# A change to a kernel

A Trainium2 kernel in raw Bass for eight cores. Each change is traced through the code before it is run; then its result is given, and at the end why.

## The inputs

From the reference program:

~~~python
kernel_name = 'mk_seq_preln_d1_jaxref_2048_32a997'
def setup_inputs(seed: int = 0):
    np.random.seed(seed)
    _w = jnp.asarray
    def _L0_attn_setup():
        import jax, jax.numpy as jnp
        import numpy as np
        D_MODEL = 2048
        D_INNER = 4096
        LN_EPS = 1e-05
        key = jax.random.key(seed)
        k1, k2, k3, k4 = jax.random.split(key, 4)
        B, S = (2, 4096)
        x = jax.random.normal(k1, (B, S, D_MODEL), dtype=jnp.float32)
        gamma = jnp.ones((D_MODEL,), dtype=jnp.float32)
        beta = jnp.zeros((D_MODEL,), dtype=jnp.float32)
        W_in = jax.random.normal(k2, (2 * D_INNER, D_MODEL), dtype=jnp.float32) * 0.02
        W_out = jax.random.normal(k3, (D_MODEL, D_INNER), dtype=jnp.float32) * 0.02
        dt_min, dt_max = (0.001, 0.1)
        dt = jax.random.uniform(k4, (D_INNER,), dtype=jnp.float32) * (dt_max - dt_min) + dt_min
        return {'x': x, 'gamma': gamma, 'beta': beta, 'W_in': W_in, 'W_out': W_out, 'dt': dt}
    _L0_attn_in = _L0_attn_setup()
    def _L0_ffn_setup():
        import jax, jax.numpy as jnp
        import numpy as np
        DIM = 2048
        HID = 5632
        ZERO_POINT = 128.0
        def _qlinear(x, wq, scale):
            W = (wq.astype(jnp.float32) - ZERO_POINT) * scale[:, None]
            return jnp.einsum('bsd,hd->bsh', x, W)
        key = jax.random.key(seed)
        ks = jax.random.split(key, 7)
        B, S = (4, 2048)
        sg = jax.random.uniform(ks[1], (HID,)) * (0.02 / np.sqrt(DIM)) + 0.0001
        su = jax.random.uniform(ks[3], (HID,)) * (0.02 / np.sqrt(DIM)) + 0.0001
        sd = jax.random.uniform(ks[5], (DIM,)) * (0.02 / np.sqrt(HID)) + 0.0001
        return {'x': jax.random.normal(ks[0], (B, S, DIM), dtype=jnp.float32), 'wq_gate': jax.random.randint(ks[2], (HID, DIM), 0, 256, dtype=jnp.int32), 's_gate': sg, 'wq_up': jax.random.randint(ks[4], (HID, DIM), 0, 256, dtype=jnp.int32), 's_up': su, 'wq_down': jax.random.randint(ks[6], (DIM, HID), 0, 256, dtype=jnp.int32), 's_down': sd}
    _L0_ffn_in = _L0_ffn_setup()
    _d = {
        "L0_attn_x": _L0_attn_in["x"],
        "L0_attn_gamma": _L0_attn_in["gamma"],
        "L0_attn_beta": _L0_attn_in["beta"],
        "L0_attn_W_in": _L0_attn_in["W_in"],
        "L0_attn_W_out": _L0_attn_in["W_out"],
        "L0_attn_dt": _L0_attn_in["dt"],
        "L0_ffn_wq_gate": _L0_ffn_in["wq_gate"],
        "L0_ffn_s_gate": _L0_ffn_in["s_gate"],
        "L0_ffn_wq_up": _L0_ffn_in["wq_up"],
        "L0_ffn_s_up": _L0_ffn_in["s_up"],
        "L0_ffn_wq_down": _L0_ffn_in["wq_down"],
        "L0_ffn_s_down": _L0_ffn_in["s_down"],
    }
    _x0 = _d["L0_attn_x"]
    _d["L0_attn_x"] = jax.random.normal(jax.random.fold_in(jax.random.key(seed), 1), (4, 8192, 2048), dtype=_x0.dtype)
    del _x0
    return _d
~~~

## The kernel

This version passes the check below. Parts that the changes do not touch are left out, as marked.

~~~python
import math
import numpy as np
import concourse.bass as bass
import concourse.mybir as mybir
from concourse.bass_utils import run_bass_kernel_spmd
from concourse.alu_op_type import AluOpType as OP
F32 = mybir.dt.float32
BF16 = mybir.dt.bfloat16
I32 = mybir.dt.int32
AF = mybir.ActivationFunctionType
AX = mybir.AxisListType.X
NCORES = 8
TPC = 4096
T = 1024
HT = 512
NS = TPC // T
D = 2048
ND = 16
NZ = 32
H = 5632
NH = 44
EPS = 1e-5
# ... lines 23 to 27 left out
NDP = ND // 2
MMT = 0.2155
# ... lines 30 to 34 left out
    def op(self, eng, key, fn, waits=(), lab=None, sem=None):
        self.n += 1
        self.q[eng].append((key, self.n, fn, tuple(waits), lab, sem))
# ... lines 38 to 59 left out
        for key, n, fn, waits, lab, sem in self.q[eng]:
# ... lines 61 to 75 left out
def build_program():
    nc = bass.Bass("TRN2", target_bir_lowering=False, dynamic_dma_scratch_size=4096)
    x_in = nc.dram_tensor("x", [NS, ND, 128, T], F32, kind="ExternalInput")
    xr_in = nc.dram_tensor("xr", [NS, 8, 128, D], F32, kind="ExternalInput")
    idm_in = nc.dram_tensor("idm", [128, 128], F32, kind="ExternalInput")
    out_hbm = nc.dram_tensor("out", [NS, ND, 128, T], F32, kind="ExternalOutput")
    winT = nc.dram_tensor("winT", [2 * NZ, 128, D], F32, kind="ExternalInput")
    woutT = nc.dram_tensor("woutT", [2 * ND, 128, D], F32, kind="ExternalInput")
    wqg = nc.dram_tensor("wqg", [NH, 128, D], I32, kind="ExternalInput")
    wqu = nc.dram_tensor("wqu", [NH, 128, D], I32, kind="ExternalInput")
    wqd = nc.dram_tensor("wqd", [4 * ND, 128, 11 * 128], I32, kind="ExternalInput")
    sg_in = nc.dram_tensor("sgc", [128, NH], F32, kind="ExternalInput")
    su_in = nc.dram_tensor("suc", [128, NH], F32, kind="ExternalInput")
    sd_in = nc.dram_tensor("sdc", [128, ND], F32, kind="ExternalInput")
    gc_in = nc.dram_tensor("gcc", [128, ND], F32, kind="ExternalInput")
    bc_in = nc.dram_tensor("bcc", [128, ND], F32, kind="ExternalInput")
    dtc_in = nc.dram_tensor("dtc", [128, NZ], F32, kind="ExternalInput")
    win_s = nc.dram_tensor("win_s", [2 * NZ, 128, D], BF16, kind="Internal")
    wout_s = nc.dram_tensor("wout_s", [2 * ND, 128, D], BF16, kind="Internal")
    wgu_s = nc.dram_tensor("wgu_s", [NP2, 7, 128, D], BF16, kind="Internal")
# ... lines 96 to 102 stand in the diff
    P = Plan()
    import contextlib
    with contextlib.ExitStack() as st:
        def sb(name, shape, dt):
            return st.enter_context(nc.sbuf_tensor(name, shape, dt))
        ar = sb("ar", [128, 68480], BF16)
        wb = [sb(f"wb{i}", [128, D], BF16) for i in range(NWB)]
        xs = [sb(f"xs{i}", [128, T], F32) for i in range(NXS)]
        tbb = sb("tbb", [128, 2 * T], F32)
        tb = [tbb[:, 0:T], tbb[:, T:2 * T]]
        gs = [sb(f"gs{i}", [128, T], F32) for i in range(4)]
        mu = sb("mu", [128, T], F32)
        r1 = sb("r1", [128, T], F32)
        ac = sb("ac", [128, T], F32)
        mr = gs[3]
        ones = sb("ones", [128, 128], F32)
        m128 = sb("m128", [128, 1], F32)
        sgt = sb("sgt", [128, NH], F32)
        sut = sb("sut", [128, NH], F32)
        sdt = sb("sdt", [128, ND], F32)
        gct = sb("gct", [128, ND], F32)
        bct = sb("bct", [128, ND], F32)
        dtw = sb("dtw", [128, NZ], F32)
        sm = sb("sm", [128, 4], F32)
        idf = sb("idf", [128, 128], F32)
        cols = sb("cols", [128, 76], F32)
        pp = [st.enter_context(nc.psum_tensor(f"pp{i}", [128, T], F32)) for i in range(4)]
        xnT = ar[:, 0:ND * T]
        QB, AB, OB = ND * T, 28672, 61440
        def actv(h, lo=0, hi=T):
            return ar[:, AB + h * T + lo:AB + h * T + hi]
# ... lines 134 to 137 left out
        cm = [cols[:, 0:8], cols[:, 8:16]]
        cr = [cols[:, 16:24], cols[:, 24:32]]
        cv, cy, ct = cols[:, 32:40], cols[:, 40:48], cols[:, 48:56]
        vp = [cols[:, 56:64], cols[:, 64:72]]
        cp = cols[:, 72:76]
        xnat = [ar[:, AB + t * 4096:AB + (t + 1) * 4096].bitcast(F32) for t in range(8)]
        xnn = [x[:, :].bitcast(BF16) for x in (xs[0], xs[1], xs[2], xs[3], tb[0], tb[1], ac, r1)]
        idb = gs[3][:, 512:576].bitcast(BF16)
        dmb = [gs[3][:, 0:128], gs[3][:, 128:256]]
        bnb = gs[3][:, 256:280]
        mv = gs[3][:, 288:304]
        def xc(i, k):
            o = (k * 7 + i - 1) * HT
            return ar[:, o:o + HT]
        def xq(i):
            return tbb[:, (i - 1) * HT // 2:i * HT // 2].bitcast(BF16)
        def ax(i, j):
            o = AB + ((i - 1) * NJ + j) * HT
# ... lines 156 to 162 stand in the diff
                     + [f"xl{i}" for i in range(NXS)] + [f"xw{i}" for i in range(NXS)])
        sems = {n: st.enter_context(nc.semaphore("s_" + n)) for n in sem_names}
        P.op("pool", -1001, lambda E: E.dma_start(dtw[:, :], dtc_in[:, :]), lab="cdw", sem="cdw")
        consts = [(idf, idm_in), (gct, gc_in), (bct, bc_in), (sgt, sg_in), (sut, su_in), (sdt, sd_in)]
        for i, (t_, h_) in enumerate(consts):
            P.op("pool", -1000 + i, lambda E, t_=t_, h_=h_: E.dma_start(t_[:, :], h_[:, :]),
                 lab="cst" if i == len(consts) - 1 else None, sem="cst")
        P.op("dve", -1000, lambda E: E.memset(ones[:, :], 1.0 / D), lab="ones")
        P.op("dve", -999, lambda E: E.memset(m128[:, :], -128.0), lab="m128")
        P.op("act", -99, lambda E: E.activation(idb, idf[:, :], AF.Copy), ["cst"], "idb")
        dps = pp[0]
        P.op("dve", -54.45, lambda E: E.tensor_reduce(sm[:, 0:1], dtw[:, :], AX, OP.min), ["cdw"], "dtm0")
        P.op("pe", -54.4, lambda E: E.matmul(dps[0:1, 0:128], sm[:, 0:1], idf[:, :], start=True, stop=True), ["dtm0", "cst"], "dtrow")
        P.op("dve", -52.45, lambda E: E.tensor_reduce(sm[0:1, 2:3], dps[0:1, 0:128], AX, OP.min), ["dtrow"], "dtm1")
        P.op("pe", -52.4, lambda E: E.matmul(dps[:, 256:257], ones[0:1, :], sm[0:1, 2:3], start=True, stop=True), ["dtm1", "ones"], "dtall")
        P.op("dve", -51.4, lambda E: E.tensor_single_scalar(sm[:, 1:2], dps[:, 256:257], float(D), OP.mult), ["dtall"], "dtmin")
# ... lines 179 to 183 left out
        clock = {"t": 0.0, "u": 0}
        free = {}
# ... lines 186 to 195 left out
        def mm_unit(parts, moving, mwait):
            nk = sum(p[3] for p in parts)
            u, t0, t1 = unit(2 * nk * MMT)
            ps = pp[u % 4]
            t = t0
            done = 0
            for kind, idx, k0, n in parts:
                te = t + 2 * n * MMT
                g = slab_use({"win": win_s, "wout": wout_s}[kind][idx], D, [f"st:{kind}:{idx}"], t, te, f"su{len(slabs)}")
                for j in range(n):
                    for hf in range(2):
                        k = k0 + j
                        waits = [f"sl{g}"] if j == 0 and hf == 0 else []
                        if done == 0 and hf == 0 and u >= 4:
                            waits.append(free[u - 4])
# ... lines 211 to 213 left out
                        P.op("pe", t + (2 * j + hf) * MMT,
                             lambda E, ps=ps, hf=hf, g=g, j=j, k=k, a=done == 0, z=done == nk - 1: E.matmul(
# ... lines 216 to 224 left out
        def take_set():
# ... lines 226 to 229 left out
            return v, pp[v % 3], [free[max(u for u in free if u % 4 == v % 3)]]
        def release(u, lab):
            if phase["two"]:
                set_free[u] = [lab]
            else:
                free[u] = lab
        def pe_slot(dur):
            if phase["two"]:
                u, ps, w = take_set()
                t0 = clock["t"]
                clock["t"] = t0 + dur
            else:
# ... lines 242 to 255 stand in the diff
            P.op("act", t0 + .7, lambda E: E.activation(rows[0:n, :], ps[0:n, 0:128], AF.Copy), [f"pt{lab}"], f"pr{lab}")
            release(u, f"pr{lab}")
            P.op("pool", t0 + 1.2, lambda E: E.dma_start(dst, rows[0:n, :]), [f"pr{lab}"], f"vo{lab}", "vo")
            return t0 + 1.2
        def spread(lab, t, dst, src, sem, w):
            P.op("sp", t, lambda E: E.dma_start(dst[:, :], src.rearrange("a p -> (a p)").unsqueeze(0).broadcast_to([128, T])), w, lab, sem)
        jobs = []
        def stream(t, src, waits, use):
            jobs.append((t, len(jobs), src, waits, use))
        def place_streams():
            jobs.sort(key=lambda j: j[:2])
            freed = []
            for i, (t, _, src, waits, use) in enumerate(jobs):
                s = i % NXS
                tl = t - 25.0
                w = list(waits)
                if i >= NXS:
                    labs, tf = freed[i - NXS]
                    w += labs if isinstance(labs, list) else [labs]
                    tl = min(max(tl, tf + 0.001), t - .5)
                P.op("sp", tl, lambda E, s=s, src=src: E.dma_start(xs[s][:, :], src), w, f"x{i}", f"xl{s}")
                freed.append(use(i, s, f"x{i}", t))
        def newton(v, y, c, t, w, lab):
            yi = y.bitcast(I32)
            P.op("dve", t, lambda E: E.tensor_single_scalar(yi, v.bitcast(I32), 1, OP.logical_shift_right), w)
            P.op("dve", t + .01, lambda E: E.tensor_scalar(yi, yi, -1.0, float(MAGIC), OP.mult, OP.add))
            for i in range(3):
# ... lines 283 to 325 stand in the diff
            newton(vp[0][:, lo:hi], cy[:, lo:hi], c, t + .01, (), f"col{s}:{lo}")
            P.op("dve", later, lambda E: E.tensor_single_scalar(v, v, EPS, OP.add))
            newton(v, cr[s % 2][:, lo:hi], c, later + .01, (), None)
        def ln1_stats(s, t, dt):
            nm = cm[s % 2]
            for k in range(8):
                hold = {}
                def one(i, sl, ld, t_, k=k, hold=hold, h=0):
                    hold[h] = sl
                    c = 2 * (k % 2) + h
                    P.op("act", t_ + h * .1, lambda E: E.activation(xs[sl][:, :], xs[sl][:, :], AF.Identity, accum_out=cp[:, c:c + 1]),
                         [ld], f"ss{s}:{k}:{h}")
                    if h == 1:
                        P.op("dve", t_ + 3.0, lambda E: E.tensor_scalar(nm[:, k:k + 1], cp[:, c - 1:c], cp[:, c:c + 1], -1.0 / D,
                                                                      OP.add, OP.mult), [f"ss{s}:{k}:1"], f"nm{s}:{k}")
                        for g in range(2):
                            z = hold[g]
                            P.op("act", t_ + 6.0 + g * .1, lambda E, z=z, g=g: E.activation(
                                xs[z][:, :], xs[z][:, :], AF.Square, bias=nm[:, k:k + 1], accum_out=vp[g][:, k:k + 1]),
                                [f"nm{s}:{k}"], f"sv{s}:{k}:{g}")
                    return f"sv{s}:{k}:{h}", t_ + 6.2
                stream(t + k * dt - .001, xr_in[s, k, :, 0:T], ["T0"], one)
                stream(t + k * dt, xr_in[s, k, :, T:D], ["T0"], lambda i, sl, ld, t_, one=one: one(i, sl, ld, t_, h=1))
            t += 7 * dt + 9.0
            P.op("dve", t, lambda E: E.tensor_tensor(cv, vp[0], vp[1], OP.add), [f"sv{s}:7:1"])
            P.op("dve", t + .01, lambda E: E.tensor_single_scalar(cv, cv, 1.0 / D, OP.mult))
            ln1_columns(s, 0, 8, t + .02, (), t + 7.0)
        def ln1_gather(s, t):
            vc = tb[0][:, 0:32]
            nm, r = cm[s % 2], cr[s % 2]
# ... lines 356 to 362 stand in the diff
            def use(c):
                def f(i, sl, ld, t):
                    P.op("dve", t, lambda E: E.tensor_tensor(xs[sl][:, :], xs[sl][:, :], mu[:, :], OP.subtract), [ld, f"mu{s}"])
                    P.op("dve", t + .1, lambda E: E.tensor_tensor(xs[sl][:, :], xs[sl][:, :], r1[:, :], OP.mult), [f"r12{s}"], f"xm{s}:{c}")
                    P.op("act", t + 1, lambda E: E.activation(xnT[:, c * T:(c + 1) * T], xs[sl][:, :], AF.Identity,
                                                              scale=gct[:, c:c + 1], bias=bct[:, c:c + 1]),
                         [f"xm{s}:{c}", "cst"] + zdone, f"xn{s}:{c}")
                    return f"xn{s}:{c}", t + 1
                return f
            for c in range(ND):
                stream(t + c * dt, x_in[s, c], [], use(c))
        xp = [gs[0], gs[1]]
        xp_free = [[], []]
        def ln2_apply(s, t0, dt, zdone):
            for k in range(8):
                t = t0 + k * dt
                for i in range(2):
                    sl = i
                    c = k + 8 * i
# ... lines 382 to 388 stand in the diff
                x11, x12, x21, x22 = a[:, 0:HT], a[:, HT:T], b[:, 0:HT], b[:, HT:T]
                P.op("act", t + 2, lambda E, x=x11, k=k: E.activation(xc(2, k), x, AF.Copy), [f"xh{s}:{k}"] + zdone)
                P.op("act", t + 2.1, lambda E, x=x22, k=k: E.activation(xc(5, k), x, AF.Copy), [f"xh{s}:{k + 8}"], f"xa{s}:{k}")
                for n, (i, p, q, op_) in enumerate([(1, x11, x22, OP.add), (3, x12, x22, OP.subtract), (4, x21, x11, OP.subtract),
                                                    (6, x11, x12, OP.add), (7, x21, x22, OP.add)]):
                    P.op("dve", t + .5 + n * .01, lambda E, i=i, p=p, q=q, op_=op_, k=k: E.tensor_tensor(xc(i, k), p, q, op_),
                         zdone, f"xv{s}:{k}" if n == 4 else None)
                for i in range(2):
                    xp_free[i] = [f"xv{s}:{k}", f"xa{s}:{k}"]
        def ln2_keep(s, t0, dt):
            for k in range(8):
                t = t0 + k * dt
                hold = {}
                def first(i, sl, ld, t_, k=k, hold=hold):
                    hold["a"] = (sl, ld)
                    return [f"xv{s}:{k}", f"xa{s}:{k}"], t_ + .5 * dt
# ... lines 405 to 411 stand in the diff
                    x11, x12, x21, x22 = a[:, 0:HT], a[:, HT:T], b[:, 0:HT], b[:, HT:T]
                    kept = [f"xcw{s}:{k - 1}"] if k else []
                    P.op("act", t_ + .2 * dt, lambda E: E.activation(xq(2), x11, AF.Copy), [f"xh{s}:{k}"] + kept)
                    P.op("act", t_ + .23 * dt, lambda E: E.activation(xq(5), x22, AF.Copy), [f"xh{s}:{k + 8}"], f"xa{s}:{k}")
                    for n, (i, p, q, op_) in enumerate([(1, x11, x22, OP.add), (3, x12, x22, OP.subtract), (4, x21, x11, OP.subtract),
                                                        (6, x11, x12, OP.add), (7, x21, x22, OP.add)]):
                        P.op("dve", t_ + (.2 + n * .05) * dt, lambda E, i=i, p=p, q=q, op_=op_: E.tensor_tensor(xq(i), p, q, op_),
                             kept, f"xv{s}:{k}" if n == 4 else None)
                    P.op("pool", t_ + .5 * dt, lambda E: E.dma_start(xc_s[s, k], tbb[:, 0:7 * HT // 2].bitcast(BF16)),
                         [f"xv{s}:{k}", f"xa{s}:{k}"], f"xcw{s}:{k}", f"xv{k % 2}")
                    return [f"xv{s}:{k}", f"xa{s}:{k}"], t_ + .5 * dt
                stream(t - .001, x2_s[s, k], [f"x2w{s}:{k}"], first)
                stream(t, x2_s[s, k + 8], [f"x2w{s}:{k + 8}"], second)
        def ln2_load(s, t, dt, w):
            for k in range(8):
                P.op("sp", t + k * dt, lambda E, k=k: E.dma_start(ar[:, k * 7 * HT:(k + 1) * 7 * HT], xc_s[s, k]),
                     w + [f"xcw{s}:{k}"], f"xk{s}:{k}", f"xk{k}")
        q_freed = []
        def staging(t, src):
# ... lines 431 to 437 left out
            assert tl < t
            P.op("sp", tl, lambda E: E.dma_start(qi_f[s], src), ws, f"q{i}", f"qi{s}")
            return qi_f[s], f"q{i}"
        MS = [(0, 5), (0, 2), (1, 5), (1, 2), (0, 1), (1, 1), (0, 3), (0, 4), (1, 3), (1, 4), (0, 6), (0, 7), (1, 6), (1, 7)]
        groups = [("gu", p, g) for p in range(NP2) for g in range(2)] + [("dn", q * NDP + d, 0) for q in range(2) for d in range(NDP)]
        def stored(kind, a, g, i):
            return f"st:{kind}:{a}:{g}:{i}"
        def dst_of(kind, a, g, i):
            if kind == "gu":
# ... lines 447 to 452 stand in the diff
        def convert(j, t, dt):
            kind, a, g = groups[j]
            if kind == "gu":
                w_ = (wqg, wqu)[g]
                srcs = [w_[a, :, 0:1024], w_[a, :, 1024:2048], w_[a + NP2, :, 0:1024], w_[a + NP2, :, 1024:2048]]
                n = 1024
            else:
# ... lines 460 to 462 left out
            tiles = [qo[0], qa[0], qa[1], qo[1]]
            A = [x[:, 0:n] for x in tiles]
            name = ["c3", "c12", "c21", "c4"]
            before = {0: ["c6"], 1: ["c7"], 2: ["c6"], 3: ["c2"]}
            for m, b in enumerate([0, 3, 1, 2]):
# ... lines 468 to 498 left out
        def a_moving(k, hf):
            return actv(k, hf * HT, (hf + 1) * HT)
        clock["t"] = 0.0
        nconv = 0
        def gate_block(s, e, zu, gu):
# ... lines 504 to 506 left out
                zls, gls, tzs, tgs = (zls, zls), (gls, gls), (tzs, tzs), (tgs, tgs)
            for hf in range(2):
                zl, gl, tz, tg = zls[hf], gls[hf], tzs[hf], tgs[hf]
                i = 2 * e + hf
                n = f"{s}:{e}:{hf}"
                A, B, C = gh(3 * (i % 2)), gh(3 * (i % 2) + 1), gh(3 * (i % 2) + 2)
                pzh, pgh = pz[:, hf * HT:(hf + 1) * HT], pg[:, hf * HT:(hf + 1) * HT]
                P.op("dve", tz + .1 + hf * .1, lambda E, A=A, pzh=pzh: E.tensor_scalar(A, pzh, 15.0, -15.0, OP.min, OP.max),
                     [zl], f"zc{n}")
                P.op("act", tz + .5 + hf * .1, lambda E, A=A: E.activation(A, A, AF.Sigmoid), [f"zc{n}"], f"sz{n}")
                P.op("dve", tg + .1 + hf * .1, lambda E, B=B, pgh=pgh: E.tensor_scalar(B, pgh, 15.0, -15.0, OP.min, OP.max),
                     [gl], f"gc{n}")
                P.op("act", tg + .3 + hf * .1, lambda E, B=B, C=C: E.activation(C, B, AF.Sigmoid),
                     [f"gc{n}"] + ([f"bc{s}:{e - 1}:{hf}"] if e else []), f"sg{n}")
                P.op("dve", tz + 2.0 + hf * .1, lambda E, A=A, pzh=pzh, e=e: E.scalar_tensor_tensor(
                    A, pzh, dtw[:, e:e + 1], A, OP.mult, OP.mult), [f"sz{n}", "dtw"], f"zt{n}")
                P.op("dve", tg + .6 + hf * .1, lambda E, B=B, C=C: E.tensor_tensor(B, B, C, OP.mult), [f"sg{n}"], f"bc{n}")
                ad = [s_out_last[s - 1]] if s > 0 else [f"nz{e // 4}"]
                P.op("dve", tg + .65 + hf * .1, lambda E, A=A, B=B, e=e, hf=hf: E.tensor_tensor(
                    actv(e, hf * HT, (hf + 1) * HT), A, B, OP.mult), ad, f"ac{n}")
            free[u_z] = f"zt{s}:{e}:1"
            free[u_g] = f"gc{s}:{e}:1"
        s_out_last = {}
        z_last = {}
        for t, at in enumerate([-60, -59, -58, -57, -56, -55, -54, -33.0]):
            P.op("sp", at, lambda E, t=t: E.dma_start(xnat[t], xr_in[0, t]), (), f"xi{t}", f"xi{t}")
        vb, vq = vp[1], cr[1]
        def stats_dve(t, at):
            for j in range(4):
                P.op("dve", at + .1 * j, lambda E, j=j: E.bn_stats(bnb[:, 6 * j:6 * j + 6], xnat[t][:, j * 512:(j + 1) * 512]), [f"xi{t}"])
# ... lines 537 to 542 left out
        def first_half(h, by_dve, t_col, t_norm, t_tr):
# ... lines 544 to 559 left out
            for c in range(ND):
                ps = pp[c % 4][:, HT:T]
# ... lines 562 to 566 left out
                dst = xnT[:, c * T + h * HT:c * T + (h + 1) * HT]
# ... lines 568 to 583 left out
        for i in range(4):
            u, _, _ = unit(0)
            d = 16 * MMT
            g = slab_use(win_s[i], D, [f"st:win:{i}"], i * d, 21.5 + (i + 1) * d, f"su{len(slabs)}")
            for hf in range(2):
                for k in range(ND):
# ... lines 590 to 595 left out
                    if k == 0:
                        w += [f"xn0:1:{12 + i}"] if hf else [f"sl{g}"]
                    last = k == ND - 1
                    P.op("pe", t, lambda E, u=u, g=g, hf=hf, k=k: E.matmul(
                        pp[u][:, hf * HT:(hf + 1) * HT], wb[g % NWB][:, k * 128:(k + 1) * 128], xnT[:, k * T + hf * HT:k * T + (hf + 1) * HT],
                        start=k == 0, stop=k == ND - 1), w, (f"su{g}" if hf else f"h0:{i}") if last else None)
            first.append((u, pp[u], (f"h0:{i}", f"su{g}"), ([21.2, 22.9, 23.6, 25.3][i], 21.5 + (i + 1) * d)))
        clock["t"] = 21.5 + 64 * MMT
        conv_at = []
        for s in range(NS):
            tz0 = clock["t"] if s else 0.0
            nxt = s + 1 < NS
            step = 2 * 32 * MMT
            if nxt:
                ln1_stats(s + 1, tz0 + 40.0, 38.0)
# ... lines 611 to 619 stand in the diff
                    continue
                if s == 0 and e == 6:
                    ln1_out(0)
                if nxt and e == 25:
                    t = ln1_out(s + 1)
# ... lines 625 to 648 stand in the diff
                u, ps, lab, t1 = mm_unit([("wout", 2 * d, 0, 16), ("wout", 2 * d + 1, 16, 16)], a_moving,
                                         lambda k: f"ac{s}:{k}:1")
                def use(d=d, ps=ps, lab=lab, s=s):
# ... lines 652 to 671 stand in the diff
                if nxt:
                    conv_at += [(to0, clock["t"], 4)]
            if s == NS - 1:
                conv_to = to0
        j = 0
        for a, b, n in conv_at:
            for i in range(n):
                convert(j, a + i * (b - a) / n, (b - a) / n)
# ... lines 680 to 686 stand in the diff
        r_free = [[last_gate] for _ in range(4)]
        r_rot = [0]
        z_free = [[free[max(u for u in free if u % 4 == 3)]] for _ in range(2)]
        u11, g12, g21, g11 = gs[2][:, 0:HT], gs[2][:, HT:T], gs[3][:, 0:HT], gs[3][:, HT:T]
        def duo(tag, nk, late, moving, mwait, slab_of):
            sets_ = [take_set() for _ in range(2)]
            X = [x[1][:, 0:HT] for x in sets_]
            Y = [x[1][:, HT:T] for x in sets_]
            Z = [pp[3][:, 0:HT], pp[3][:, HT:T]]
# ... lines 696 to 699 left out
            t = clock["t"]
# ... lines 701 to 705 left out
            for n in range(14):
                key, src, ncol, kept, off, opens, closes = slab_of(n, *MS[n])
# ... lines 708 to 716 left out
            for n, k0, k1 in runs:
# ... lines 718 to 721 left out
                sl, off = first[n, "g"]
                for k in range(k0, k1):
                    w = list(mwait(i, k))
# ... lines 725 to 790 left out
        def dn_duo(s, q, w):
# ... lines 792 to 798 left out
            dst = y_s if q == 0 else out_hbm
            for g in range(2):
# ... lines 801 to 803 left out
                def rows(dd, first, early, late, g=g, r=r, d=d):
                    src = x2_s[s, dd] if q == 0 else y_s[s, dd]
                    kept = f"x2w{s}:{dd}" if q == 0 else f"yw{s}:{dd}"
                    sd = sdt[:, dd:dd + 1]
                    def use(i, sl, ld, t):
                        def add(at, half, ps, ws, lab):
                            v = xs[sl][:, half]
                            P.op("dve", at, lambda E: E.scalar_tensor_tensor(v, ps, sd, v, OP.mult, OP.add), ws, lab)
                        add(te[g, 1] + .4 + .1 * (dd >= 8), first, r, [ld, f"rr{tag}:{g}", "cst"], f"pr{tag}:{dd}")
                        (eh, eb, el, em), (lh, lb, ll, lm) = early, late
                        add(te[g, em] + .1, eh, eb, [f"m{tag}:{g}:{em}"], el)
                        add(te[g, lm] + .1, lh, lb, [f"m{tag}:{g}:{lm}"], ll)
                        done = f"{'yw' if q == 0 else 'ow'}{s}:{dd}"
                        P.op("pool", te[g, lm] + .6, lambda E: E.dma_start(dst[s, dd], xs[sl][:, :]), [ll], done, f"xw{sl}")
                        return done, te[g, lm] + 8.0
                    stream(te[g, 1] + .3 + .01 * (dd >= 8), src, [kept], use)
                rows(d, lo, (hi, X[g], f"e12{tag}:{g}", 3), (lo, Y[g], f"e11{tag}:{g}", 7))
                rows(d + 8, hi, (lo, Y[g], f"e21{tag}:{g}", 4), (hi, X[g], f"e22{tag}:{g}", 6))
                r_free[ri] = [f"pr{tag}:{d + 8}"]
# ... lines 823 to 856 stand in the diff
        for i in range(direct):
            bf, n, kept, t0, t1, last = slabs[i]
            src = winT[i] if i < 2 * NZ else woutT[i - 2 * NZ]
            t = t0 - 14.0 if i else -21.0
            view, ld = staging(t, src)
            slot = wb[i % NWB]
            w = [ld] + ([slabs[i - NWB][5]] + slabs[i - NWB][2] if i >= NWB else [])
            if i % 2:
                P.op("act", t, lambda E, slot=slot, view=view: E.activation(slot[:, :], view, AF.Copy, bias=0.0, scale=1.0),
                     w, f"sl{i}")
            else:
                P.op("dve", t, lambda E, slot=slot, view=view: E.tensor_copy(slot[:, :], view), w, f"sl{i}")
            q_freed.append((f"sl{i}", t))
            P.op("pool", t + 1, lambda E, bf=bf, slot=slot: E.dma_start(bf, slot[:, :]), [f"sl{i}"], kept[0], f"ws{i % NWB}")
        for g in range(direct, len(slabs)):
            src, n, kept, t0, t1, last = slabs[g]
# ... lines 873 to 878 left out
        with nc.Block() as blk:
            @blk.gpsimd
            def _(e):
                for s in sems.values():
                    e.sem_clear(s)
        with nc.Block() as blk:
            @blk.sync
            def _(e):
                P.emit("sp", e, sems)
            @blk.tensor
            def _(e):
                P.emit("pe", e, sems)
            @blk.vector
            def _(e):
                P.emit("dve", e, sems)
            @blk.scalar
            def _(e):
                P.emit("act", e, sems)
            @blk.gpsimd
            def _(e):
# ... lines 899 to 939 left out
~~~

## The check

Each version is built for the chip and then run in the instruction-level simulator with its race detector on. The run must end, and the outputs must be finite and agree with the reference within bounds. A version can fail by a data race, a semaphore race, a deadlock, NaN or inf, wrong values, a read of memory that it has not written, or a refusal by the build. The simulator fills memory that was never written with NaN and refuses most reads of bytes that still belong to an earlier tile.

## Change 1, to the kernel above

~~~diff
--- before.py
+++ after.py
@@ -96,7 +96,6 @@
     wdn_s = nc.dram_tensor("wdn_s", [2 * NDP, 7, 128, NJ * 128], BF16, kind="Internal")
     vec_s = nc.dram_tensor("vec_s", [NS, 32, 128], F32, kind="Internal")
     vec2_s = nc.dram_tensor("vec2_s", [NS, 16, 128], F32, kind="Internal")
-    acc_s = nc.dram_tensor("acc_s", [NS, 128, T], F32, kind="Internal")
     x2_s = nc.dram_tensor("x2_s", [NS, ND, 128, T], F32, kind="Internal")
     y_s = nc.dram_tensor("y_s", [NS, ND, 128, T], F32, kind="Internal")
     xc_s = nc.dram_tensor("xc_s", [NS, 8, 128, 7 * HT], BF16, kind="Internal")
@@ -156,7 +155,7 @@
             return ar[:, o:o + HT]
         def gh(i):
             return gs[i // 2][:, (i % 2) * HT:(i % 2 + 1) * HT]
-        sem_names = (["pe", "dve", "act", "pool", "cst", "cdw", "aw", "al", "vo", "vmu", "vr", "vs", "vmr"] + [f"xi{i}" for i in range(8)]
+        sem_names = (["pe", "dve", "act", "pool", "cst", "cdw", "vo", "vmu", "vr", "vs", "vmr", "vmb"] + [f"xi{i}" for i in range(8)]
                      + [f"wb{i}" for i in range(NWB)] + [f"ws{i}" for i in range(NWB)]
                      + [f"qi{i}" for i in range(NQI)] + [f"qb{i}" for i in range(3)] + [f"qs{i}" for i in range(5)]
                      + [f"xp{i}" for i in range(2)] + [f"xk{i}" for i in range(8)] + ["xv0", "xv1"]
@@ -242,14 +241,18 @@
                 u, t0, _ = unit(dur)
                 ps, w = pp[u % 4], ([free[u - 4]] if u >= 4 else [])
             return u, ps, w, t0
-        def column_sums(src_label, dst, lab, w2=()):
-            u, ps, w, t0 = pe_slot(2.0)
-            for j in range(8):
-                P.op("pe", t0 + .2 * j, lambda E, j=j: E.matmul(ps[:, j:j + 1], ac[:, j * 128:(j + 1) * 128], ones[:, 0:1], start=True, stop=True),
-                     [src_label, "ones"] + w if j == 0 else [], f"pe{lab}" if j == 7 else None)
-            P.op("dve", t0 + 2.1, lambda E: E.tensor_copy(dst, ps[:, 0:8]), [f"pe{lab}"] + list(w2), lab)
+        def column_sums(pairs, dst, lab):
+            u, ps, w, t0 = pe_slot(2.0 * len(pairs))
+            for n, (tile, ready) in enumerate(pairs):
+                for j in range(8):
+                    P.op("pe", t0 + 2.0 * n + .2 * j, lambda E, n=n, j=j, tile=tile: E.matmul(
+                        ps[:, 8 * n + j:8 * n + j + 1], tile[:, j * 128:(j + 1) * 128], ones[:, 0:1], start=True, stop=True),
+                         [ready, "ones"] + (w if n == 0 else []) if j == 0 else [],
+                         f"pe{lab}" if (n, j) == (len(pairs) - 1, 7) else None)
+            t1 = t0 + 2.0 * len(pairs) + .1
+            P.op("dve", t1, lambda E: E.tensor_copy(dst, ps[:, 0:8 * len(pairs)]), [f"pe{lab}"], lab)
             release(u, lab)
-            return t0 + 2.1
+            return t1
         def rows_out(lab, src, n, rows, dst, w):
             u, ps, wp, t0 = pe_slot(.6)
             P.op("pe", t0, lambda E: E.matmul(ps[0:n, 0:128], src, idf[:, :], start=True, stop=True), w + wp, f"pt{lab}")
@@ -283,43 +286,30 @@
                 P.op("dve", t + .02 + i / 30, lambda E: E.tensor_tensor(c, y, y, OP.mult))
                 P.op("dve", t + .03 + i / 30, lambda E: E.scalar_tensor_tensor(c, c, -0.5, v, OP.mult, OP.mult))
                 P.op("dve", t + .04 + i / 30, lambda E: E.scalar_tensor_tensor(y, c, 1.5, y, OP.add, OP.mult), (), lab if i == 2 else None)
-        def acc_load(s, t, w):
-            P.op("sp", t, lambda E: E.dma_start(ac[:, :], acc_s[s]), [f"asw{s}"] + w, f"alf{s}", "al")
-        def ln2_tiles():
+        def mean_tile(s):
+            return gs[0] if s < NS - 1 else ar[:, OB:OB + 2 * T].bitcast(F32)
+        def square_tile(s):
+            return gs[2] if s < NS - 1 else ar[:, OB + 4 * T:OB + 6 * T].bitcast(F32)
+        def ln2_columns(s):
             if phase["two"]:
-                return tbb[:, 1792:1824], tbb[:, 1824:1952]
-            return tb[0][:, 0:32], tb[0][:, 128:256]
-        def ln2_mean(tag, w=()):
-            vc, _ = ln2_tiles()
-            column_sums(f"al{tag}", vc[:, 0:8], f"cm{tag}", w)
-        def ln2_mean_out(s, tag, w):
-            vc, rt = ln2_tiles()
-            t = rows_out(f"m{tag}", vc[:, 0:8], 8, rt, vec2_s[s, 0:8], [f"cm{tag}"])
-            spread(f"{tag}mu", t + 8.0, mu, vec2_s[s, 0:8], "vmu", [f"vom{tag}"] + w)
-        def ln2_var(tag):
-            vc, _ = ln2_tiles()
-            t = column_sums(f"{tag}v{ND - 1}", vc[:, 16:24], f"cv{tag}")
-            P.op("dve", t + .1, lambda E: E.tensor_single_scalar(vc[:, 16:24], vc[:, 16:24], EPS, OP.add))
-            newton(vc[:, 16:24], vc[:, 8:16], vc[:, 24:32], t + .2, (), f"cr{tag}")
-        def ln2_var_out(s, tag, w):
-            vc, rt = ln2_tiles()
-            t = rows_out(f"r{tag}", vc[:, 8:16], 8, rt, vec2_s[s, 8:16], [f"cr{tag}"])
-            spread(f"{tag}r1", t + 8.0, r1, vec2_s[s, 8:16], "vr", [f"vor{tag}"] + w)
-        def ln_var(tag, t, dt, src, w):
-            def use(c):
-                def f(i, s, ld, t):
-                    P.op("dve", t, lambda E: E.tensor_tensor(xs[s][:, :], xs[s][:, :], mu[:, :], OP.subtract),
-                         [ld, f"{tag}mu"], f"{tag}c{c}")
-                    P.op("act", t + .5, lambda E: E.activation(xs[s][:, :], xs[s][:, :], AF.Square), [f"{tag}c{c}"], f"{tag}q{c}")
-                    if c == 0:
-                        P.op("dve", t + 3, lambda E: E.tensor_copy(ac[:, :], xs[s][:, :]), [f"{tag}q{c}"], f"{tag}v{c}")
-                    else:
-                        P.op("dve", t + 3, lambda E: E.tensor_tensor(ac[:, :], ac[:, :], xs[s][:, :], OP.add),
-                             [f"{tag}q{c}"], f"{tag}v{c}")
-                    return f"{tag}v{c}", t + 3
-                return f
-            for c in range(ND):
-                stream(t + c * dt, src[c], w(c), use(c))
+                vc, rt = tbb[:, 1792:1840], tbb[:, 1840:1968]
+            else:
+                vc, rt = tb[0][:, 256:304], tb[0][:, 384:512]
+            m, y, q, c = [vc[:, 8 * i:8 * i + 8] for i in range(4)]
+            d = vc[:, 32:48]
+            t = column_sums([(tb[1], f"as{s}:{ND - 1}"), (square_tile(s), f"aq{s}:{ND - 1}")], d, f"cs{s}")
+            m_, q_ = d[:, 0:8], d[:, 8:16]
+            P.op("dve", t + 8.0, lambda E: E.tensor_tensor(c, m_, m_, OP.mult))
+            P.op("dve", t + 8.1, lambda E: E.tensor_tensor(q, q_, c, OP.subtract))
+            P.op("dve", t + 8.2, lambda E: E.tensor_scalar(q, q, 0.0, EPS, OP.max, OP.add))
+            newton(q, y, c, t + 8.3, (), None)
+            P.op("dve", t + 8.6, lambda E: E.tensor_tensor(m, m_, cm[s % 2], OP.subtract), (), f"cf{s}")
+            return vc[:, 0:16], rt
+        def ln2_out(s, tiles):
+            rows_out(f"b{s}", tiles[0], 16, tiles[1], vec2_s[s], [f"cf{s}"])
+        def ln2_vectors(s, t, w):
+            spread(f"f{s}mu", t, mu, vec2_s[s, 0:8], "vmu", [f"vob{s}"] + w)
+            spread(f"f{s}r1", t + .1, r1, vec2_s[s, 8:16], "vr", [f"vob{s}"] + w)
         def ln1_columns(s, lo, hi, t, w, later):
             v, c = cv[:, lo:hi], ct[:, lo:hi]
             P.op("dve", t, lambda E: E.tensor_scalar(vp[0][:, lo:hi], v, 1.0 + EPS, EPS * EPS, OP.mult, OP.add), w)
@@ -356,7 +346,7 @@
             P.op("dve", t, lambda E: E.tensor_single_scalar(vc[:, 0:8], nm, -1.0, OP.mult), ["tr1:15"] if s == 0 else [])
             P.op("dve", t + .01, lambda E: E.tensor_copy(vc[:, 8:16], cy))
             P.op("dve", t + .02, lambda E: E.tensor_single_scalar(vc[:, 16:24], r, 1.0, OP.add))
-            P.op("dve", t + .03, lambda E: E.tensor_tensor(vc[:, 24:32], vc[:, 0:8], r, OP.mult), (), f"vc{s}")
+            P.op("dve", t + .03, lambda E: E.tensor_tensor(vc[:, 24:32], vc[:, 0:8], vc[:, 16:24], OP.mult), (), f"vc{s}")
         def ln1_out(s):
             return rows_out(f"a{s}", tb[0][:, 0:32], 32, tb[0][:, 128:256], vec_s[s], [f"vc{s}"])
         def ln1_apply(s, t, dt, zdone):
@@ -382,7 +372,7 @@
                     P.op("sp", t - .55 * dt + i * .1, lambda E, sl=sl, c=c: E.dma_start(xp[sl][:, :], x2_s[s, c]),
                          [f"x2w{s}:{c}"] + xp_free[sl], f"xp{s}:{c}", f"xp{sl}")
                     P.op("dve", t + i * .2, lambda E, sl=sl: E.tensor_tensor(xp[sl][:, :], xp[sl][:, :], mu[:, :], OP.subtract),
-                         [f"xp{s}:{c}"])
+                         [f"xp{s}:{c}", f"f{s}mu"])
                     P.op("dve", t + .1 + i * .2, lambda E, sl=sl: E.tensor_tensor(xp[sl][:, :], xp[sl][:, :], r1[:, :], OP.mult),
                          [f"f{s}r1"], f"xh{s}:{c}")
                 a, b = xp
@@ -405,7 +395,7 @@
                 def second(i, sl, ld, t_, k=k, hold=hold):
                     tiles = [hold["a"], (sl, ld)]
                     for n, (z, l) in enumerate(tiles):
-                        P.op("dve", t_ + n * .06 * dt, lambda E, z=z: E.tensor_tensor(xs[z][:, :], xs[z][:, :], mu[:, :], OP.subtract), [l])
+                        P.op("dve", t_ + n * .06 * dt, lambda E, z=z: E.tensor_tensor(xs[z][:, :], xs[z][:, :], mu[:, :], OP.subtract), [l, f"f{s}mu"])
                         P.op("dve", t_ + (n * .06 + .03) * dt, lambda E, z=z: E.tensor_tensor(xs[z][:, :], xs[z][:, :], r1[:, :], OP.mult),
                              [f"f{s}r1"], f"xh{s}:{k + 8 * n}")
                     a, b = xs[tiles[0][0]], xs[tiles[1][0]]
@@ -447,6 +437,7 @@
                 n = MS.index((g, i))
                 return wgu_s[a, n // 2, :, (n % 2) * 1024:(n % 2 + 1) * 1024]
             return wdn_s[a, i - 1]
+        kept_done = [stored(*groups[-1], i) for i in (3, 4, 7, 2, 6)]
         o_uses = [[] for _ in range(5)]
         o_rot = [0]
         q_labels = []
@@ -611,9 +602,6 @@
                 ln1_gather(s + 1, tz0 + 40.0 + 7 * 38.0 + 9.0 + 8.0)
                 if s == 0:
                     ln1_gather(0, 63.0)
-            else:
-                acc_load(0, tz0 + 2.0, [f"x2{s - 1}:{ND - 1}"])
-                ln_var("f0", tz0 + 58.0, 16.0, [x2_s[0, c] for c in range(ND)], lambda c: [f"x2w0:{c}"])
             for e in range(NZ):
                 if s == 0 and e < 2:
                     gate_block(0, e, first[2 * e], first[2 * e + 1])
@@ -625,24 +613,23 @@
                     was = [f"xm{s}:15"] if s else ["tr1:15"]
                     spread(f"mu{s + 1}", t + 8.0, mu, vec_s[s + 1, 0:8], "vmu", [f"voa{s + 1}"] + was)
                     spread(f"r12{s + 1}", t + 8.1, r1, vec_s[s + 1, 8:16], "vr", [f"voa{s + 1}"] + was)
-                if not nxt and e == 1:
-                    ln2_mean("f0")
-                if not nxt and e == 2:
-                    ln2_mean_out(0, "f0", [f"xm{s}:15"])
-                if not nxt and e == 25:
-                    ln2_var("f0")
-                if not nxt and e == 26:
-                    ln2_var_out(0, "f0", [f"xm{s}:15"])
+                if not nxt and e == 4:
+                    ln2_vectors(0, clock["t"], [f"xm{s}:15"])
+                if s and e == 2:
+                    ln2_out(s - 1, c2)
                 if e == 27:
                     t = clock["t"]
-                    was = [f"voa{s}"] + ([f"x2{s - 1}:15"] if s else ["tr1:15"])
-                    spread(f"S{s}", t, ac, vec_s[s, 16:24], "vs", was + ([] if nxt else ["pecvf0"]))
+                    was = [f"voa{s}"] + ([f"w{s - 1}:15"] if s else ["tr1:15"])
+                    spread(f"S{s}", t, ac, vec_s[s, 16:24], "vs", was)
                     spread(f"MR{s}", t + .1, mr, vec_s[s, 24:32], "vmr", was)
                 zu = mm_unit([("win", 2 * e, 0, 16)], z_moving, lambda k: f"xn{s}:{k}" if s else None)
+                if s and e == 0:
+                    c2 = ln2_columns(s - 1)
                 gu = mm_unit([("win", 2 * e + 1, 0, 16)], z_moving, lambda k: None)
                 gate_block(s, e, zu, gu)
                 z_last[s] = gu[2]
             to0 = clock["t"]
+            spread(f"MU{s}", to0 + 6.0, mean_tile(s), vec_s[s, 0:8], "vmb", [f"voa{s}"] + ([f"ac{s}:{NZ - 1}:1"] if nxt else kept_done))
             if nxt:
                 ln1_apply(s + 1, to0 + 9.0, 12.0, [z_last[s]])
             for d in range(ND):
@@ -652,20 +639,24 @@
                     def f(i, sl, ld, t):
                         P.op("dve", t, lambda E: E.tensor_tensor(xs[sl][:, :], xs[sl][:, :], ac[:, :], OP.mult), [ld, f"S{s}"])
                         P.op("dve", t + .1, lambda E: E.tensor_tensor(xs[sl][:, :], xs[sl][:, :], mr[:, :], OP.subtract), [f"MR{s}"])
-                        P.op("dve", t + 5.2, lambda E: E.tensor_tensor(xs[sl][:, :], xs[sl][:, :], ps[:, :], OP.add),
-                             [lab], f"x2{s}:{d}")
+                        P.op("dve", t + 5.2, lambda E: E.tensor_tensor(xs[sl][:, :], xs[sl][:, :], ps[:, :], OP.add), [lab], f"w{s}:{d}")
+                        P.op("act", t + 6.3, lambda E: E.activation(ps[:, :], xs[sl][:, :], AF.Square), [f"w{s}:{d}"], f"sq{s}:{d}")
+                        aw, aq = tb[1], square_tile(s)
                         if d == 0:
-                            P.op("dve", t + 6.4, lambda E: E.tensor_copy(tb[1], xs[sl][:, :]), [f"asw{s - 1}"] if s else [f"tr1:{ND - 1}"], f"as{s}:{d}")
+                            P.op("dve", t + 6.4, lambda E: E.tensor_copy(aw, xs[sl][:, :]), [] if s else [f"tr1:{ND - 1}"], f"as{s}:{d}")
+                            P.op("dve", t + 7.6, lambda E: E.tensor_copy(aq[:, :], ps[:, :]),
+                                 [f"sq{s}:{d}"] + ([] if s < NS - 1 else kept_done), f"aq{s}:{d}")
                         else:
-                            P.op("dve", t + 6.4, lambda E: E.tensor_tensor(tb[1], tb[1], xs[sl][:, :], OP.add), (), f"as{s}:{d}")
-                        P.op("pool", t + 5.7, lambda E: E.dma_start(x2_s[s, d], xs[sl][:, :]), [f"x2{s}:{d}"],
+                            P.op("dve", t + 6.4, lambda E: E.tensor_tensor(aw, aw, xs[sl][:, :], OP.add), (), f"as{s}:{d}")
+                            P.op("dve", t + 7.6, lambda E: E.tensor_tensor(aq[:, :], aq[:, :], ps[:, :], OP.add), [f"sq{s}:{d}"], f"aq{s}:{d}")
+                        P.op("pool", t + 7.7, lambda E: E.tensor_tensor(xs[sl][:, :], xs[sl][:, :], mean_tile(s)[:, :], OP.add),
+                             [f"as{s}:{d}", f"sq{s}:{d}", f"MU{s}"], f"x2{s}:{d}")
+                        P.op("pool", t + 7.8, lambda E: E.dma_start(x2_s[s, d], xs[sl][:, :]), [f"x2{s}:{d}"],
                              f"x2w{s}:{d}", f"xw{sl}")
-                        if d == ND - 1:
-                            P.op("pool", t + 7.0, lambda E: E.dma_start(acc_s[s], tb[1]), [f"as{s}:{d}"], f"asw{s}", "aw")
-                        return [f"x2w{s}:{d}", f"as{s}:{d}"], t + 13.0
+                        return f"x2w{s}:{d}", t + 16.0
                     return f
                 stream(t1 - 5.0, x_in[s, d], [], use())
-                free[u] = f"x2{s}:{d}"
+                free[u] = f"aq{s}:{d}"
             s_out_last[s] = lab
             if s:
                 conv_at += [(tz0 + 12.0 * (s == 1), to0, 18 if s == NS - 1 else 17)]
@@ -680,7 +671,7 @@
                 j += 1
         assert j == len(groups)
         conv_done = [f"c6:{len(groups) - 1}", f"c21:{len(groups) - 1}"]
-        kept_done = [o_uses[o][0] for o in range(5)]
+        assert set(kept_done) == {o_uses[o][0] for o in range(5)}
         phase["two"] = True
         last_gate = f"ac{NS - 1}:{NZ - 1}:1"
         RT = [gs[0][:, 0:HT], gs[0][:, HT:T], gs[1][:, 0:HT], gs[1][:, HT:T]]
@@ -823,34 +814,27 @@
             return f"m{tag}:1:7"
         xp_free[0] = xp_free[1] = [last_gate]
         ln2_apply(0, conv_to + 16.0, 24.0, [z_last[NS - 1]] + conv_done)
-        gates = [f"x2{NS - 1}:{ND - 1}"]
-        war = [s_out_last[NS - 1]] + kept_done
+        gates = [f"w{NS - 1}:{ND - 1}"]
+        war = [s_out_last[NS - 1], f"x2{NS - 1}:{ND - 1}"] + kept_done
         r_free[:] = [xp_free[0]] * 4
         for s in range(NS):
             nxt = s + 1 < NS
-            tag = f"f{s + 1}"
-            src = [x2_s[s + 1, c] for c in range(ND)] if nxt else None
-            wx = lambda c, s=s: [f"x2w{s + 1}:{c}"]
             for q in range(2):
                 t0 = clock["t"]
                 if nxt and q == 0:
-                    acc_load(s + 1, t0 + .5, [f"pecvf{s}", f"x2{NS - 1}:{ND - 1}"])
-                    ln_var(tag, t0 + 76.0, 10.4, src, wx)
+                    ln2_vectors(s + 1, t0 + 60.0, [f"xh{s}:15"])
                 if nxt and q == 1:
                     ln2_keep(s + 1, t0 + 4.0, 29.0)
                 for j in range(NJ):
-                    if nxt and j == 1 and q == 0:
-                        ln2_mean(tag, [] if s else [f"asw{NS - 1}"])
-                    if nxt and j == 2 and q == 0:
-                        ln2_mean_out(s + 1, tag, [f"xh{s}:15"])
+                    if (s, q, j) == (0, 0, 1):
+                        c2 = ln2_columns(NS - 1)
+                        war = war + [f"pecs{NS - 1}"]
+                    if (s, q, j) == (0, 0, 3):
+                        ln2_out(NS - 1, c2)
                     gates, zl = gu_pair(s, q, j, gates, war)
                 if nxt and q == 1:
                     ln2_load(s + 1, clock["t"] + 1.0, 12.0, [zl])
                 for w in range(NDP // 2):
-                    if nxt and q == 0 and w == 0:
-                        ln2_var(tag)
-                    if nxt and q == 0 and w == 1:
-                        ln2_var_out(s + 1, tag, [f"xh{s}:15"])
                     dl = dn_duo(s, q, w)
                 war = [dl]
         direct = 2 * NZ + 2 * ND
~~~

### Trace

1. The diff, in order.
   - `acc_s` and semaphores `aw`, `al` go; `vmb` comes.
   - `column_sums` takes a list of tiles and fills 8 PSUM columns for each.
   - The `acc_load`/`ln_var` statistics are replaced by `mean_tile` (gs[0], or `ar` at OB), `square_tile` (gs[2], or `ar` at OB+4T), `ln2_columns`, `ln2_out` and `ln2_vectors`.
   - MR becomes mean·(r+1). `ln2_apply` and `ln2_keep` wait on `f{s}mu`.
   - `kept_done` is formed early from `stored(...)` labels, and an assert checks it later.
   - The z loop calls `ln2_columns(s-1)` at e=0, `ln2_out` at e=2 and `ln2_vectors(0)` at e=4 of the last pass. A `MU{s}` spread is added at `to0 + 6.0`.
   - The out loop adds an ACT Square into `ps`, the `aq` accumulation and a Pool add of the mean. `free[u]` becomes `aq{s}:{d}`.
   - Phase two: `gates`, `war` and the calls are rewired.

2. Is the arithmetic equal? S = 1+r, and now w = x·S − mean·(1+r) + ps. Pool then adds mean, giving x + (x−mean)·r + ps, the earlier x2. The variance of x2 over features equals that of w, and q = E[w²] − m², clamped at 0, plus EPS. `cm` holds −mean, so `m - cm` is the mean of x2. The values agree.

3. Is `cm[s % 2]` still intact when used? `ln2_columns(s-1)` at e=0 of pass s reads `cm[(s-1)%2]` near tz0 + 6.9 + 4.1 + 8.6 ≈ tz0+19.6 on DVE. `ln1_stats(s + 1, tz0 + 40.0, 38.0)` rewrites that tile on DVE later in key order. Closed.

4. Operand rules. Square writes fp32 into PSUM from ACT, a 4-byte write, which the Trainium skill's PSUM page allows. `aq` reads one PSUM and one SBUF input on DVE, also allowed. Pool's add takes `xs` and `mean_tile`, both SBUF. The 16 single matmuls in one bank each use `start=True`; clearing bits leaves data in place and nothing accumulates there.

5. Is the PSUM slot released too early? `aq{s}:{d}` waits `sq{s}:{d}`, which waits `w{s}:{d}`; it is the last reader of `ps`. The PE unit u+4 waits `free[u]`. Closed. For tb[1], DVE runs `cs{s}` after `pecs{s}`, before the next pass's first copy into tb[1].

6. gs[2] as the square tile. Gate tiles are `gh(0..5)`: gs[0]=gh0,gh1; gs[1]=gh2,gh3; gs[2]=gh4,gh5. In pass s+1, e=0, hf=1, B=gh4 is first written by `gc`, waiting on `gl`, the label of the `gu` unit. `ln2_columns(s)` is placed between `zu` and `gu`, so its PE reads precede `gl`; the skill's TensorE page says matmuls complete in program order. Closed.

7. gs[0] as the mean tile for s = 0, 1, 2. The write `MU{s}` waits `ac{s}:31:1`, after the final gate uses. Its readers are the Pool adds `x2{s}:{d}`, which wait `as`, `sq` and `MU`. Next writer: `gate_block(s+1, 0, ...)`, i=0, A=gh(0)=gs[0][:,0:512], by `P.op("dve", tz + .1 ..., [zl], f"zc{n}")`. What orders Pool's `x2{s}:15` before it?
   - `zl` is a PE label. That `zu` unit waits `free[u-4]` = `aq{s}:12`, slab loads and `xn{s+1}:k`. None follows `x2{s}:15`.
   - DVE's queue before `zc` contains `w`, `as` and `aq` of d=15; `aq` waits only on ACT's `sq`. None waits for Pool's add.
   - `x2w{s}:15`, the DMA behind it, frees an `xs` slot. Sorted jobs put d=15 at t1−5 ≈ to0+216, after `ln1_apply`'s last at to0+189. The next streams are `ln1_stats(s+2)` at tz0+40, and none exist when s+1 = 3. Their loads come after the e=0 slabs.
   - `ad` (`s_out_last`) is a PE label and guards only the later `ac` write.
   So no printed wait orders Pool's read of gs[0] for d=15 against the `zc` write.

8. Does nominal time hide it? Pool's add is keyed t1+2.7 and reads 1024 fp32 columns, over 2 µs; `zc` comes near t1+7. The margin is only a few microseconds of timing, and engines are independent. A wait hidden in lines 504 to 506 or in `emit` could close it, but the printed `zc` op names only `[zl]`. Likewise `gc` hf=0 writes gh1 in gs[0] after `gl`; `column_sums` ahead of it waits `as` and `aq`, not `x2`. The race stands for all three pass boundaries, s = 0 first.

9. The last pass. Mean tile: `ar` 61440..63488; square tile: 65536..67584, below 68480. `MU{3}` and `aq{3}:0` wait `kept_done`. In phase two `war` names `x2{3}:15`, closing the same hazard there, and `pecs{3}` is added from j=1. With NJ = 11 the square bytes meet ax(7, 6..9), so j=1 is soon enough. The explicit `x2` wait here has no counterpart at the earlier boundaries.

10. Could Pool or SP block for ever on `kept_done`? `x2{3}:0` has key about to0+16.5 and waits `MU{3}`, which waits the last stores. The store keys lie in lines 468 to 498, left out, as does the code that fills `o_uses` for the assert. Undecided.

11. Phase-two scratch: `vc` at tbb 1792..1840 and `rt` at 1840..1968 overlay the tail of tb[1]. They are written after `pecs3`, which ends the reads of tb[1]. `xq` stops at 1792. Closed.

12. `ln2_vectors(0)` waits `xm3:15` and `vob0`; later ones wait `xh{s}:15` and `vob`. `vob3` is issued at (0,0,3), long before its use. Closed.

13. Weighing: arithmetic, PSUM release and gs[2] hold. The unordered pair is Pool's read of gs[0] in `x2{s}:15` against DVE's `zc{s+1}:0:0`. It is met first, at the turn from pass 0 to pass 1, and a detector that follows waits sees it whatever the timing. The forecast is a data race, with residual doubt for unseen lines.

Verdict before the run: it fails with a data race (chance of passing: 27 in 100).

### Result

The version failed with a data race.

~~~text
RaceCondition: Single-core race (core 0)
WRITE(gs0) without proper synchronization with prior op READ(gs0) which is Pool instruction #140, but this WRITE is only synchronized with Pool instructions through #131.
Prior Instruction I-53562 :  PL TensorTensor out=[dt.float32@xs2_set:[[1024, 128], [1, 1024]]] in=[dt.float32@xs2_set:[[1024, 128], [1, 1024]], dt.float32@gs0_set:[[1024, 128], [1, 1024]]] op=AluOpType.add  update:S[s_pool]++1
Current Instruction I-35986 : DVE TensorScalarPtr out=[dt.float32@gs0_set:[[1024, 128], [1, 512]]] in=[dt.float32@pp2_set:[[1024, 128], [1, 512]], 15, -15] op0=AluOpType.min reverse0=False op1=AluOpType.max reverse1=False apply_transpose=False is_tensor_scalar_addr=False is_scalar_tensor_tensor=False is_tensor_tensor_scan=False negate_second_output=False  update:S[s_dve]++1
~~~

## Trying a fix

Step 7 found this fault. The prior op, Pool instruction #140, is an `x2{s}:{d}` add reading `gs[0]`; the current DVE clamp from pp2 is the next pass's `zc`, synchronized only through Pool #131. `zc` must wait for `x2{s - 1}:{ND - 1}`, which also covers the later `gc`.

~~~diff
--- before.py
+++ after.py
@@ -504,5 +504,5 @@
                 pzh, pgh = pz[:, hf * HT:(hf + 1) * HT], pg[:, hf * HT:(hf + 1) * HT]
                 P.op("dve", tz + .1 + hf * .1, lambda E, A=A, pzh=pzh: E.tensor_scalar(A, pzh, 15.0, -15.0, OP.min, OP.max),
-                     [zl], f"zc{n}")
+                     [zl] + ([f"x2{s - 1}:{ND - 1}"] if s and i == 0 else []), f"zc{n}")
                 P.op("act", tz + .5 + hf * .1, lambda E, A=A: E.activation(A, A, AF.Sigmoid), [f"zc{n}"], f"sz{n}")
                 P.op("dve", tg + .1 + hf * .1, lambda E, B=B, pgh=pgh: E.tensor_scalar(B, pgh, 15.0, -15.0, OP.min, OP.max),
~~~

The first overwrite of `gs[0]` in each later pass now follows Pool's last add, and DVE order carries that to `gc`. The add is keyed at t1 + 2.7, before the clamp, and waits only on earlier work, so a wait cycle is unlikely. The last pass already names `x2{NS - 1}:{ND - 1}` in `war`. Remaining doubt: the wait on `kept_done`, whose stores are unseen, and the shared `vo` counts could hide a second fault. Chance of passing: 79 in 100.

The patched version passed the check.

The run confirms that one wait, on the first clamp of each later pass, orders Pool's last add before `gs[0]` is overwritten; DVE's queue covers the later `gc`. The forecast's doubts over `kept_done` and `vo` showed no fault in this run. The patched version was not run on a chip. It is a cure that keeps the whole change and gives up only overlap of that add with the clamp and the DVE work behind it.

## Why change 1 failed

The rule is in the code and the message: an overwrite on one engine needs a wait that follows the reader on another. A PE release label does not give it when the reader does not feed that label. Before the change no printed line of the output loop made Pool read `gs[0]`, so the gate clamp's `[zl]` had no such reader to cover.

The Trainium skill's architecture page calls unsynchronized engine access to the same memory a real hazard. A late Pool add on a chip could read gate values as the mean.

The trace in hindsight. The forecast was right, by the true cause. Step 7 decided it: it asked what orders Pool's `x2{s}:15` before the `zc` write and went through the PE label, the DVE queue, the `xs` slots and `ad`. Its counts hold: `aq{s}:12` is four units back, the last stream falls near to0+216, and `ln1_apply` ends at to0+189.

Step 8 left open a wait hidden in lines 504 to 506 or in `emit`; the message settles that none orders the pair. It placed the race first at the turn from pass 0. The printed unit count supports that: 64 projection units, two `rows_out` units and 16 output units make the next `zu` unit 82, which falls on `pp2`. Its second place, the `gc` write of `gh(1)`, follows the guarded `zc` in DVE's queue in the patched version. Step 10's doubt over `kept_done` rested on left-out lines; the patched version keeps those waits and ends.

To carry over. When a buffer reused at a phase boundary gains a reader on another engine, list the next phase's first writes to each half of it and find a wait that follows that reader; a PSUM release label that the reader does not feed is no such wait.
